# A change to a kernel

A Trainium2 kernel in raw Bass. Each change is traced through the code before it is run; then its result is given, and at the end why.

## The inputs

From the reference program:

~~~python
kernel_name = 'mk_dlrm_tower_d1_rec_r8_b2b877'
~~~

The reference program's inputs, by name, type and shape:

~~~text
dense_ctx: float32 [512, 16]
ids: int32 [512, 32]
tbl_0: float32 [125000, 16]
tbl_1: float32 [1250, 16]
tbl_2: float32 [125000, 16]
tbl_3: float32 [125000, 16]
tbl_4: float32 [1250, 16]
tbl_5: float32 [12500, 16]
tbl_6: float32 [1250, 16]
tbl_7: float32 [1000, 16]
tbl_8: float32 [12500, 16]
tbl_9: float32 [125000, 16]
tbl_10: float32 [1000, 16]
tbl_11: float32 [125000, 16]
tbl_12: float32 [12500, 16]
tbl_13: float32 [1000, 16]
tbl_14: float32 [1000, 16]
tbl_15: float32 [1000, 16]
tbl_16: float32 [1250, 16]
tbl_17: float32 [12500, 16]
tbl_18: float32 [125000, 16]
tbl_19: float32 [1250, 16]
tbl_20: float32 [125000, 16]
tbl_21: float32 [1000, 16]
tbl_22: float32 [1250, 16]
tbl_23: float32 [1000, 16]
tbl_24: float32 [1250, 16]
tbl_25: float32 [1250, 16]
tbl_26: float32 [1250, 16]
tbl_27: float32 [1250, 16]
tbl_28: float32 [12500, 16]
tbl_29: float32 [1000, 16]
tbl_30: float32 [1250, 16]
tbl_31: float32 [1000, 16]
W_top1: float32 [208, 512]
b_top1: float32 [512]
W_top2: float32 [512, 256]
b_top2: float32 [256]
W_top3: float32 [256, 1]
L0_rec_W0: float32 [32, 32, 64]
L0_rec_W1: float32 [32, 64, 64]
L0_rec_W2: float32 [32, 64, 64]
~~~

## The kernel

This version passes the check below.

~~~python
from contextlib import ExitStack
import numpy as np
import concourse.bass as bass
from concourse import mybir
F32 = mybir.dt.float32
I32 = mybir.dt.int32
ALU = mybir.AluOpType
ACT = mybir.ActivationFunctionType
AXIS = mybir.AxisListType
B, M, D, K = 512, 32, 16, 64
SAMPLES = [16, 24] + [32] * 6 + [24]
NP = len(SAMPLES)
START = [sum(SAMPLES[:_p]) for _p in range(NP + 1)]
C = max(SAMPLES) * D
GATHERS = [M * _n // 128 for _n in SAMPLES for _t in range(2)]
GATHERS_BEFORE = [sum(GATHERS[:_k]) for _k in range(2 * NP + 1)]
ROWS = 2 * M
DELTAS = 4
H = 32
H1, H2 = 512, 256
N1, N2 = H1 // 128, H2 // 128
EARLY = NP - 2
EARLY_COLUMNS, LATE = 2 * START[EARLY], 2 * (START[NP] - START[EARLY])
NV = 3
NZP = 3
R0_SLOTS, R1_SLOTS = 3, 3
GATHERED = 4
STAGES = [(0, 0)]
for _p in range(NP):
    STAGES.append((1, _p))
    if _p + 1 < NP:
        STAGES.append((0, _p + 1))
    if _p > 0:
        STAGES.append((2, _p - 1))
STAGES.append((2, NP - 1))
AHEAD = 2
LAYERS = [_stage for _stage in STAGES if _stage[0] > 0]
LAYERS[1:3] = [(2, 0), (1, 1)]
SELECTED = [_stage for _stage in LAYERS if _stage == (2, 0) or _stage[0] == 1 and _stage[1] < NP - 1]
BY_LOAD = [_stage for _stage in LAYERS if _stage not in SELECTED]
HALVES = 3
def pool_chunks(n, p):
    few = {(1, 0): 0, (1, 1): 0, (2, 0): 0, (2, 5): 4, (2, 6): 6, (2, 7): 6, (2, 8): 4}
    return few.get((n, p), 4 if n == 1 else 2)
def form_buffer(n, p):
    return 0 if n == 1 or p == NP - 1 else 1
def form_loads(n, p):
    return NP + 1 if (n, p) == (2, NP - 1) else p + 1
def at_once(n, p, k):
    return p > 0 and n > 0 and (n == 2 or k < 2)
def vector_units(n, p):
    if n == 0:
        return [(0, 0, 0, 4)]
    chunks = pool_chunks(n, p)
    units = [(0, 0, 0, 4), (0, 1, 0, 4), (1, 0, 0, 4 - max(0, chunks - 4))]
    if chunks < 4:
        units.append((1, 1, 0, 4 - chunks))
    return units
def pool_units(n, p):
    if n == 0:
        return []
    chunks = pool_chunks(n, p)
    first = 4 - min(4, chunks)
    units = [(1, s, s + 2) for s in range(first, 4, 2)]
    return units + [(0, s, s + 2) for s in range(4 - max(0, chunks - 4), 4, 2)]
VECTOR_AT, POOL_BEFORE, STAGE_AT = {}, {}, {}
_w = 0
for _k, _stage in enumerate(STAGES):
    if _stage == (1, 1):
        for _u in range(AHEAD):
            VECTOR_AT[2, 0, _u] = len(VECTOR_AT)
    for _u in range(AHEAD if _stage == (2, 0) else 0, len(vector_units(*_stage))):
        VECTOR_AT[(*_stage, _u)] = len(VECTOR_AT)
    POOL_BEFORE[_stage], STAGE_AT[_stage] = _w, _k
    _w += len(pool_units(*_stage))
def pool_after_q(stage, q):
    last = [k for k, unit in enumerate(pool_units(*stage)) if unit[0] == q]
    return POOL_BEFORE[stage] + last[-1] + 1 if last else None
def vector_after(stage):
    return VECTOR_AT[(*stage, len(vector_units(*stage)) - 1)] + 1
def pool_after(stage):
    return POOL_BEFORE[stage] + len(pool_units(*stage))
def build(nc, table, ids, base, w0, w0_mirror, not_twice, w12, select, dense, w_top1, b_top1, w_top2, b_top2, w_top3,
          out):
    x0_dram = nc.dram_tensor("x0_rows", (NP, 2, ROWS * C), F32).ap()
    with ExitStack() as ctx:
        def sb(name, shape, dt=F32):
            return ctx.enter_context(nc.sbuf_tensor(name, shape, dt))
        def sem(name):
            return ctx.enter_context(nc.semaphore(name))
        ids_all = sb("ids_all", [128, GATHERS_BEFORE[-1]], I32)
        table_base = sb("table_base", [128, GATHERS_BEFORE[-1]], I32)
        row_index = sb("row_index", [128, GATHERS_BEFORE[-1]], I32)
        gathered_rows = sb("gathered_rows", [128, GATHERED, max(GATHERS), D])
        h_form = sb("h_form", [128, 2, C])
        r0_forms = sb("r0_forms", [128, R0_SLOTS, 2, 4, C])
        r1_forms = sb("r1_forms", [128, R1_SLOTS, 2, 4, C])
        xj1_forms = [sb(f"xj1_forms{k}", [128, 2, C]) for k in range(2)]
        z_vector = sb("z_vector", [128, NV, 2, 4, C])
        z_pool = sb("z_pool", [128, NZP, 2, 2, C])
        z_square = sb("z_square", [128, 2, C])
        xj0_form = sb("xj0_form", [128, 2, C])
        w0_sb = sb("w0_sb", [128, 5, K])
        w0_extra = sb("w0_extra", [128, 4, K])
        fold_mask = sb("fold_mask", [128, 1])
        w12_sb = sb("w12_sb", [128, 2, 2, 8, K])
        select_sb = sb("select_sb", [128, 128])
        x_sb = [sb(f"x{n + 1}_sb", [128, C]) for n in range(3)]
        d_sums = sb("d_sums", [128, 3, B // 2])
        w_top1_sb = sb("w_top1_sb", [128, 2, H1])
        w_top2_sb = sb("w_top2_sb", [128, N1, H2])
        w_top3_sb = sb("w_top3_sb", [128, N2])
        b_top1_sb = sb("b_top1_sb", [128, N1])
        b_top2_sb = sb("b_top2_sb", [128, N2])
        spare = r0_forms[:, (NP - 3) % R0_SLOTS].rearrange("p t s c -> p (t s c)")
        spare_at = [0]
        def from_spare(columns):
            at = spare_at[0]
            spare_at[0] += columns
            return spare[:, at:at + columns]
        top_in = {pairs: from_spare(4 * (START[pairs[1]] - START[pairs[0]])).rearrange("p (f t c) -> p f t c", f=2, t=2)
                  for pairs in ((0, EARLY), (EARLY, NP))}
        hidden1 = from_spare(N1 * EARLY_COLUMNS).rearrange("p (k c) -> p k c", k=N1)
        hidden2 = from_spare(N2 * EARLY_COLUMNS).rearrange("p (k c) -> p k c", k=N2)
        late1 = from_spare(N1 * LATE).rearrange("p (k c) -> p k c", k=N1)
        late2 = from_spare(N2 * LATE).rearrange("p (k c) -> p k c", k=N2)
        xj0_last = z_square
        y_sb = h_form[0:1, 0].rearrange("o (t b) -> o t b", t=2)
        left = ctx.enter_context(nc.psum_tensor("left", [128, 2, 2, C], F32))
        result = [ctx.enter_context(nc.psum_tensor(f"result{n}", [128, C], F32)) for n in range(3)]
        y_psum = ctx.enter_context(nc.psum_tensor("y_psum", [128, B], F32))
        early_banks = [y_psum, result[0]]
        late1_psum = [left[:, 0, t, 0:2 * LATE].rearrange("p (k c) -> p k c", c=LATE) for t in range(2)]
        late2_psum = [left[:, 1, t] for t in range(2)]
        late3_psum = result[1]
        ids_loaded = sem("ids_loaded")
        w0_loaded = sem("w0_loaded")
        w12_loaded = sem("w12_loaded")
        select_loaded = sem("select_loaded")
        top_loaded = sem("top_loaded")
        w0_folded = sem("w0_folded")
        index_ready = sem("index_ready")
        rows_gathered = [[sem(f"rows_gathered_p{p}_t{t}") for t in range(2)] for p in range(NP)]
        xj0_loaded = [sem(f"xj0_loaded_t{t}") for t in range(2)]
        xj0_last_loaded = [sem(f"xj0_last_loaded_t{t}") for t in range(2)]
        left0_copied = sem("left0_copied")
        x0_stored = [[sem(f"x0_stored_p{p}_t{t}") for t in range(2)] for p in range(NP)]
        h_loaded = [sem(f"h_loaded_t{t}") for t in range(2)]
        r0_loaded = [[sem(f"r0_loaded_{k}_t{t}") for t in range(2)] for k in range(R0_SLOTS)]
        r1_loaded = [[sem(f"r1_loaded_{k}_t{t}") for t in range(2)] for k in range(R1_SLOTS)]
        xj1_loaded = [[sem(f"xj1_loaded{k}_t{t}") for t in range(2)] for k in range(2)]
        selected = sem("selected")
        left_copied = sem("left_copied")
        z_vector_ready = sem("z_vector_ready")
        z_vector_used = sem("z_vector_used")
        z_half_ready = sem("z_half_ready")
        z_pool_ready = sem("z_pool_ready")
        z_pool_used = sem("z_pool_used")
        z_square_ready = sem("z_square_ready")
        z_square_used = sem("z_square_used")
        x_ready = [sem(f"x{n + 1}_ready") for n in range(3)]
        x_summed = [sem(f"x{n + 1}_summed") for n in range(3)]
        early_in_ready = sem("early_in_ready")
        early_summed = sem("early_summed")
        early_ready = sem("early_ready")
        late_in_ready = sem("late_in_ready")
        late1_summed = sem("late1_summed")
        late2_summed = sem("late2_summed")
        late3_summed = sem("late3_summed")
        late1_by_scalar = sem("late1_by_scalar")
        late1_by_vector = sem("late1_by_vector")
        late2_by_scalar = sem("late2_by_scalar")
        late2_by_vector = sem("late2_by_vector")
        y_ready = sem("y_ready")
        y_stored = sem("y_stored")
        block = ctx.enter_context(nc.Block())
        def columns(p):
            return SAMPLES[p] * D
        def r_form(q, p, t):
            forms = r0_forms[:, p % R0_SLOTS, t] if q == 0 else r1_forms[:, p % R1_SLOTS, t]
            return forms.rearrange("p s c -> p (s c)")[:, 0:4 * columns(p)].rearrange("p (s c) -> p s c", s=4)
        def r_forms(q, p):
            forms = r0_forms[:, p % R0_SLOTS] if q == 0 else r1_forms[:, p % R1_SLOTS]
            return forms.rearrange("p t s c -> p t (s c)")[:, :, 0:4 * columns(p)].rearrange(
                "p t (s c) -> p t s c", s=4)
        def x0_rows(p, t):
            return x0_dram[p, t, 0:ROWS * columns(p)].rearrange("(r c) -> r c", r=ROWS)
        def result_of(n, p):
            return result[1] if (n, p) == (2, NP - 1) else result[n]
        def left_copies(stage, t):
            return 2 * STAGE_AT[stage] + t + 1
        @block.sync
        def _(sp):
            def store_x0(p, t):
                gathers = GATHERS[2 * p + t]
                sp.wait_ge(rows_gathered[p][t], 16 * gathers)
                for copy in range(2):
                    rows = x0_dram[p, t, M * copy * columns(p):M * (copy + 1) * columns(p)]
                    sp.dma_start(rows.rearrange("(g r d) -> r g d", r=128, d=D),
                                 gathered_rows[:, (2 * p + t) % GATHERED, 0:gathers]
                                 ).then_inc(x0_stored[p][t], 16)
            def load_h(p, t):
                sp.wait_ge(x0_stored[p][t], 32)
                if p > 0:
                    sp.wait_ge(left_copied, left_copies((0, p - 1), t))
                    sp.wait_ge(z_square_ready, 2 * (p - 1) + t + 1)
                sp.dma_start(h_form[:, t, 0:columns(p)],
                             x0_rows(p, t)[0:H].unsqueeze(1).broadcast_to([H, DELTAS, columns(p)])
                             ).then_inc(h_loaded[t], 16)
            def rotated(p, t, q):
                rows, width = x0_dram[p, t], columns(p)
                return bass.AP(tensor=rows.tensor, offset=rows.offset + (16 * q + 1) * width,
                               ap=[[width, H], [4 * width, DELTAS], [1, 4 * width]])
            def load_r0(p, t):
                if p >= R0_SLOTS:
                    sp.wait_ge(z_vector_ready, 2 * vector_after((2, p - R0_SLOTS)))
                    for n in (1, 2):
                        if pool_after_q((n, p - R0_SLOTS), 0):
                            sp.wait_ge(z_pool_ready, 2 * pool_after_q((n, p - R0_SLOTS), 0))
                sp.dma_start(r_form(0, p, t).rearrange("p s c -> p (s c)"), rotated(p, t, 0)
                             ).then_inc(r0_loaded[p % R0_SLOTS][t], 16)
            def load_r1(p, t):
                if p >= R1_SLOTS:
                    sp.wait_ge(z_vector_ready, 2 * vector_after((2, p - R1_SLOTS)))
                    sp.wait_ge(z_pool_ready, 2 * pool_after((2, p - R1_SLOTS)))
                sp.dma_start(r_form(1, p, t).rearrange("p s c -> p (s c)"), rotated(p, t, 1)
                             ).then_inc(r1_loaded[p % R1_SLOTS][t], 16)
            def load_top():
                sp.dma_start(w_top1_sb[:, 0], w_top1[0:128]).then_inc(top_loaded, 16)
                sp.dma_start(w_top1_sb[0:K + D, 1], w_top1[128:128 + K + D]).then_inc(top_loaded, 16)
                sp.dma_start(w_top2_sb[:], w_top2).then_inc(top_loaded, 16)
                sp.dma_start(w_top3_sb[:], w_top3).then_inc(top_loaded, 16)
                sp.dma_start(b_top1_sb[:], b_top1).then_inc(top_loaded, 16)
                sp.dma_start(b_top2_sb[:], b_top2).then_inc(top_loaded, 16)
            sp.dma_start(ids_all[:], ids).then_inc(ids_loaded, 16)
            for p in range(NP):
                store_x0(p, 0)
                load_h(p, 0)
                if p == 0:
                    load_r0(p, 0)
                store_x0(p, 1)
                if p > 0:
                    load_r0(p, 0)
                load_h(p, 1)
                load_r0(p, 1)
                for t in range(2):
                    load_r1(p, t)
                if p == 5:
                    load_top()
            for k, samples in enumerate((slice(0, START[EARLY]), slice(START[EARLY], B // 2))):
                sp.wait_ge(y_ready, k + 1)
                sp.dma_start(out.rearrange("(t b) o -> o t b", t=2)[:, :, samples], y_sb[:, :, samples]
                             ).then_inc(y_stored, 16)
            sp.wait_ge(y_stored, 32)
        @block.gpsimd
        def _(pool):
            rows = [(half, g) for half in range(2 * NP) for g in range(GATHERS[half])]
            def gather(first, end):
                for half, g in rows[first:end]:
                    p, t = divmod(half, 2)
                    if half >= GATHERED and g == 0:
                        before = divmod(half - GATHERED, 2)
                        pool.wait_ge(x0_stored[before[0]][before[1]], 32)
                    at = GATHERS_BEFORE[half] + g
                    nc.gpsimd.indirect_dma_start(
                        gathered_rows[:, half % GATHERED, g], None, table,
                        bass.IndirectOffsetOnAxis(ap=row_index[:, at:at + 1], axis=0)
                    ).then_inc(rows_gathered[p][t], 16)
            def products(n, p):
                for k, (q, s0, s1) in enumerate(pool_units(n, p)):
                    unit = POOL_BEFORE[n, p] + k
                    if k == 0:
                        for t in range(2):
                            pool.wait_ge(r1_loaded[p % R1_SLOTS][t], 16 * (p // R1_SLOTS + 1))
                            pool.wait_ge(r0_loaded[p % R0_SLOTS][t], 16 * (p // R0_SLOTS + 1))
                            pool.wait_ge(xj1_loaded[form_buffer(n, p)][t], 16 * form_loads(n, p))
                    if unit >= NZP:
                        pool.wait_ge(z_pool_used, unit - NZP + 1)
                    nc.gpsimd.tensor_tensor(
                        z_pool[:, unit % NZP, :, :, 0:columns(p)], r_forms(q, p)[:, :, s0:s1],
                        xj1_forms[form_buffer(n, p)][:, :, 0:columns(p)].unsqueeze(2).broadcast_to(
                            [128, 2, s1 - s0, columns(p)]), ALU.mult
                    ).then_inc(z_pool_ready, 2)
            pool.wait_ge(ids_loaded, 32)
            nc.gpsimd.tensor_tensor(row_index[:], ids_all[:], table_base[:], ALU.add).then_inc(index_ready, 1)
            pool.wait_ge(index_ready, 1)
            gather(0, GATHERS_BEFORE[4])
            for p, used in ((2, VECTOR_AT[1, 0, 1]), (3, VECTOR_AT[1, 1, 0])):
                pool.wait_ge(selected, SELECTED.index((1, p - 2)) + 1)
                for k in range(4):
                    gather(GATHERS_BEFORE[2 * p] + 4 * k, GATHERS_BEFORE[2 * p] + 4 * k + 4)
                    pool.wait_ge(z_vector_used, used + k)
            first = GATHERS_BEFORE[8]
            gather(first, first + 4)
            first += 4
            for n, p in STAGES:
                if pool_units(n, p):
                    products(n, p)
                    gathers = 4 if (n, p) == (1, 2) else 8
                    gather(first, first + gathers)
                    first += gathers
        @block.scalar
        def _(act):
            def left_free(stage, t):
                at = STAGE_AT[stage]
                if at > 0:
                    act.wait_ge(z_vector_ready, 2 * vector_after(STAGES[at - 1]) - 1 + t)
            def copy_h(p):
                for t in range(2):
                    act.wait_ge(h_loaded[t], 16 * (p + 1))
                    left_free((0, p), t)
                    h_rows = h_form[:, t, 0:columns(p)]
                    nc.scalar.activation(left[:, 1, t, 0:columns(p)], h_rows, ACT.Copy).then_inc(left_copied, 1)
                    if p > 0:
                        act.wait_ge(z_square_used, p)
                    nc.scalar.activation(z_square[:, t, 0:columns(p)], h_rows, ACT.Square).then_inc(z_square_ready, 1)
            def copy_xj1(n, p):
                for t in range(2):
                    act.wait_ge(xj1_loaded[form_buffer(n, p)][t], 16 * form_loads(n, p))
                    left_free((n, p), t)
                    nc.scalar.activation(left[:, 1, t, 0:columns(p)],
                                         xj1_forms[form_buffer(n, p)][:, t, 0:columns(p)], ACT.Copy
                                         ).then_inc(left_copied, 1)
            def relu(n, p):
                act.wait_ge(z_vector_used, vector_after((n, p)))
                if p > 0:
                    act.wait_ge(x_summed[n], p)
                    if n < 2:
                        if (n + 1, p - 1) in SELECTED:
                            act.wait_ge(selected, SELECTED.index((n + 1, p - 1)) + 1)
                        for t in range(2):
                            if n == 1 and p > 1:
                                act.wait_ge(xj0_loaded[t], 16 * (p - 1))
                            act.wait_ge(xj1_loaded[n][t], 16 * p)
                nc.scalar.activation(x_sb[n][:, 0:columns(p)], result_of(n, p)[:, 0:columns(p)], ACT.Relu
                                     ).then_inc(x_ready[n], 1)
            def sum_d(n, p, copied):
                act.wait_ge(x_ready[n], p + 1)
                for b in range(SAMPLES[p]):
                    rows = slice(D * b, D * b + D)
                    done = nc.scalar.activation(copied[:, rows], x_sb[n][:, rows], ACT.Copy,
                                                accum_out=d_sums[:, n, START[p] + b:START[p] + b + 1])
                done.then_inc(x_summed[n], 1)
            def load_xj1(n, p):
                act.wait_ge(x_ready[n - 1], p + 1)
                buffer = form_buffer(n, p)
                if form_loads(n, p) > 1:
                    before = (1, NP - 1) if (n, p) == (2, NP - 1) else (n, p - 1)
                    act.wait_ge(left_copied, left_copies(before, 1))
                    act.wait_ge(z_pool_ready, 2 * pool_after(before))
                for t in range(2):
                    rows = x_sb[n - 1][K * t + H:K * t + K, 0:columns(p)]
                    act.dma_start(xj1_forms[buffer][:, t, 0:columns(p)],
                                  rows.unsqueeze(1).broadcast_to([H, DELTAS, columns(p)])
                                  ).then_inc(xj1_loaded[buffer][t], 16)
            def load_xj0(n, p):
                act.wait_ge(x_ready[n - 1], p + 1)
                if n == 1:
                    act.wait_ge(z_square_used, NP)
                elif p > 1:
                    act.wait_ge(left0_copied, 2 * BY_LOAD.index((2, p - 1)) + 2)
                for t in range(2):
                    rows = x_sb[n - 1][K * t:K * t + H, 0:columns(p)]
                    home, loaded = (xj0_form, xj0_loaded) if n == 2 else (xj0_last, xj0_last_loaded)
                    act.dma_start(home[:, t, 0:columns(p)], rows.unsqueeze(1).broadcast_to([H, DELTAS, columns(p)])
                                  ).then_inc(loaded[t], 16)
            def copy_xj0(n, p):
                before = LAYERS[LAYERS.index((n, p)) - 1]
                for t in range(2):
                    if n == 2:
                        act.wait_ge(xj0_loaded[t], 16 * p)
                    else:
                        act.wait_ge(xj0_last_loaded[t], 16)
                    act.wait_ge(z_vector_ready, 2 * VECTOR_AT[(*before, 1)] + 1 + t)
                    home = xj0_form if n == 2 else xj0_last
                    nc.scalar.activation(left[:, 0, t, 0:columns(p)], home[:, t, 0:columns(p)], ACT.Copy
                                         ).then_inc(left0_copied, 1)
            def top_block(n, t, pairs, ready):
                samples = slice(START[pairs[0]], START[pairs[1]])
                nc.scalar.activation(top_in[pairs][K * (n % 2):K * (n % 2) + K, n // 2, t],
                                     d_sums[K * t:K * t + K, n, samples], ACT.Copy).then_inc(ready, 1)
            def y_out(pairs, bank):
                first, end = START[pairs[0]], START[pairs[1]]
                nc.scalar.activation(y_sb[:, :, first:end],
                                     bank[0:1, 0:2 * (end - first)].rearrange("o (t b) -> o t b", t=2),
                                     ACT.Copy).then_inc(y_ready, 1)
            def early_inputs():
                for n in range(3):
                    act.wait_ge(x_summed[n], EARLY)
                    for t in range(2):
                        top_block(n, t, (0, EARLY), early_in_ready)
            def early(k):
                act.wait_ge(early_summed, k + 1)
                bank = early_banks[k % 2]
                if k < N1:
                    nc.scalar.activation(hidden1[:, k], bank[:, 0:EARLY_COLUMNS], ACT.Relu,
                                         bias=b_top1_sb[:, k:k + 1]).then_inc(early_ready, 1)
                elif k < N1 + N2:
                    nc.scalar.activation(hidden2[:, k - N1], bank[:, 0:EARLY_COLUMNS], ACT.Relu,
                                         bias=b_top2_sb[:, k - N1:k - N1 + 1]).then_inc(early_ready, 1)
                else:
                    y_out((0, EARLY), bank)
            act.dma_start(table_base[:], base).then_inc(ids_loaded, 16)
            act.dma_start(w0_sb[:], w0).then_inc(w0_loaded, 16)
            act.dma_start(w0_extra[:], w0_mirror).then_inc(w0_loaded, 16)
            act.dma_start(fold_mask[:], not_twice).then_inc(w0_loaded, 16)
            act.dma_start(select_sb[:], select).then_inc(select_loaded, 16)
            act.dma_start(w12_sb[:], w12).then_inc(w12_loaded, 16)
            copy_h(0)
            relu(0, 0)
            load_xj1(1, 0)
            for p in range(NP - 1):
                if p < 2:
                    copy_xj1(1, p)
                if p > 1:
                    copy_xj0(2, p - 1)
                copy_h(p + 1)
                relu(1, p)
                if p > 0:
                    load_xj0(2, p)
                if p > 0:
                    copy_xj1(2, p - 1)
                relu(0, p + 1)
                if p + 1 == NP - 1:
                    load_xj0(1, p + 1)
                load_xj1(1, p + 1)
                if p + 1 == NP - 1:
                    copy_xj0(1, p + 1)
                if p > 1:
                    sum_d(2, p - 2, x_sb[2])
                if p > 0:
                    copy_xj1(1, p + 1)
                    if p + 1 < NP - 1:
                        if p > 1:
                            act.wait_ge(x_summed[2], p - 1)
                        sum_d(0, p + 1, x_sb[2])
                        act.wait_ge(x_summed[0], p + 2)
                    relu(2, p - 1)
                load_xj1(2, p)
            last = NP - 1
            copy_xj0(2, last - 1)
            act.wait_ge(z_vector_ready, 2 * vector_after((2, EARLY - 1)))
            act.wait_ge(z_pool_ready, 2 * pool_after((2, EARLY - 1)))
            for pairs in top_in:
                act.dma_start(top_in[pairs][K:K + D, 1], dense[:, :, START[pairs[0]]:START[pairs[1]]]
                              ).then_inc(top_loaded, 16)
            early_inputs()
            copy_xj1(2, last - 1)
            relu(1, last)
            load_xj0(2, last)
            load_xj1(2, last)
            act.wait_ge(top_loaded, 16 * 8)
            early(0)
            copy_xj0(2, last)
            for k in range(1, N1):
                early(k)
            copy_xj1(2, last)
            relu(2, last - 1)
            for n in range(2):
                act.wait_ge(x_summed[n], NP)
                for t in range(2):
                    top_block(n, t, (EARLY, NP), late_in_ready)
            for k in range(N1, N1 + N2):
                early(k)
            relu(2, last)
            act.wait_ge(x_summed[2], NP)
            top_block(2, 0, (EARLY, NP), late_in_ready)
            early(N1 + N2)
            act.wait_ge(late1_summed, 1)
            for k in range(N1 // 2):
                nc.scalar.activation(late1[:, k], late1_psum[0][:, k], ACT.Relu,
                                     bias=b_top1_sb[:, k:k + 1]).then_inc(late1_by_scalar, 1)
            act.wait_ge(late2_summed, 1)
            nc.scalar.activation(late2[:, 0], late2_psum[0][:, 0:LATE], ACT.Relu,
                                 bias=b_top2_sb[:, 0:1]).then_inc(late2_by_scalar, 1)
            act.wait_ge(late3_summed, 1)
            y_out((EARLY, NP), late3_psum)
        @block.vector
        def _(dve):
            def sum_d(n, p):
                dve.wait_ge(x_ready[n], p + 1)
                nc.vector.tensor_reduce(d_sums[:, n, START[p]:START[p + 1]],
                                        x_sb[n][:, 0:columns(p)].rearrange("p (b d) -> p b d", d=D),
                                        AXIS.X, ALU.add).then_inc(x_summed[n], 1)
            def products(n, p, k):
                j, q, s0, s1 = vector_units(n, p)[k]
                unit = VECTOR_AT[n, p, k]
                bank = 1 if n == 0 else j
                def inputs(t):
                    if n == 0:
                        dve.wait_ge(r0_loaded[p % R0_SLOTS][t], 16 * (p // R0_SLOTS + 1))
                    if n == 1 and k == 1:
                        dve.wait_ge(r1_loaded[p % R1_SLOTS][t], 16 * (p // R1_SLOTS + 1))
                    if bank == 1:
                        dve.wait_ge(left_copied, left_copies((n, p), t))
                    elif k == 0 and (n, p) in SELECTED:
                        dve.wait_ge(selected, SELECTED.index((n, p)) + 1)
                    elif k == 0:
                        dve.wait_ge(left0_copied, 2 * BY_LOAD.index((n, p)) + t + 1)
                if unit >= NV:
                    dve.wait_ge(z_vector_used, unit - NV + 1)
                if at_once(n, p, k):
                    for t in range(2):
                        inputs(t)
                    nc.vector.tensor_tensor(
                        z_vector[:, unit % NV, :, 0:s1 - s0, 0:columns(p)],
                        left[:, bank, :, 0:columns(p)].unsqueeze(2).broadcast_to([128, 2, s1 - s0, columns(p)]),
                        r_forms(q, p)[:, :, s0:s1], ALU.mult).then_inc(z_vector_ready, 2)
                    return
                def product(t, first, end):
                    return nc.vector.tensor_tensor(
                        z_vector[:, unit % NV, t, first - s0:end - s0, 0:columns(p)],
                        left[:, bank, t, 0:columns(p)].unsqueeze(1).broadcast_to([128, end - first, columns(p)]),
                        r_form(q, p, t)[:, first:end], ALU.mult)
                for t in range(2):
                    inputs(t)
                    if n == 0 and p < HALVES and t == 1:
                        product(t, s0, s0 + 2).then_inc(z_half_ready, 1)
                        product(t, s0 + 2, s1).then_inc(z_vector_ready, 1)
                    else:
                        product(t, s0, s1).then_inc(z_vector_ready, 1)
            dve.wait_ge(w0_loaded, 48)
            nc.vector.tensor_tensor(w0_sb[:, 0:3], w0_sb[:, 0:3], w0_extra[:, 0:3], ALU.add).then_inc(w0_folded, 1)
            nc.vector.scalar_tensor_tensor(w0_sb[:, 3], w0_extra[:, 3], fold_mask[:, 0:1], w0_sb[:, 3],
                                           ALU.mult, ALU.add).then_inc(w0_folded, 1)
            products(0, 0, 0)
            for p in range(NP):
                for k in range(len(vector_units(1, p))):
                    products(1, p, k)
                    if k == 1:
                        if p < 2 or p == NP - 1:
                            sum_d(0, p)
                        if p == 1:
                            sum_d(1, 0)
                        if p == NP - 1:
                            sum_d(2, p - 2)
                if p + 1 < NP:
                    products(0, p + 1, 0)
                if p == 0:
                    for k in range(AHEAD):
                        products(2, 0, k)
                else:
                    for k in range(AHEAD if p == 1 else 0, len(vector_units(2, p - 1))):
                        products(2, p - 1, k)
                        if k == (2 if p == 1 else 1):
                            sum_d(1, p)
            for k in range(len(vector_units(2, NP - 1))):
                products(2, NP - 1, k)
                if k == 1:
                    sum_d(2, NP - 2)
            sum_d(2, NP - 1)
            dve.wait_ge(x_summed[2], NP)
            nc.vector.tensor_copy(top_in[EARLY, NP][0:K, 1, 1],
                                  d_sums[K:2 * K, 2, START[EARLY]:START[NP]]).then_inc(late_in_ready, 1)
            dve.wait_ge(late1_summed, 2)
            for k in range(N1 // 2, N1):
                nc.vector.tensor_scalar(late1[:, k], late1_psum[1][:, k - N1 // 2], b_top1_sb[:, k:k + 1], 0.0,
                                        ALU.add, ALU.max).then_inc(late1_by_vector, 1)
            dve.wait_ge(late2_summed, 2)
            nc.vector.tensor_scalar(late2[:, 1], late2_psum[1][:, 0:LATE], b_top2_sb[:, 1:2], 0.0,
                                    ALU.add, ALU.max).then_inc(late2_by_vector, 1)
        @block.tensor
        def _(pe):
            def side_by_side(n, p, weights, z, first, last):
                for t in range(2):
                    done = nc.tensor.matmul(result_of(n, p)[K * t:K * t + K, 0:columns(p)], weights, z[:, t, 0:columns(p)],
                                            start=first, stop=last)
                return done
            def vector_unit(n, p, k, last=False):
                j, q, s0, s1 = vector_units(n, p)[k]
                unit = VECTOR_AT[n, p, k]
                pe.wait_ge(z_vector_ready, 2 * unit + 2)
                if k == 0 and (n, p) == (2, NP - 1):
                    pe.wait_ge(x_ready[1], NP)
                elif k == 0 and p > 0:
                    pe.wait_ge(x_ready[n], p)
                for s in range(s0, s1):
                    done = side_by_side(n, p, w12_sb[:, n - 1, j, 4 * q + s], z_vector[:, unit % NV, :, s - s0],
                                        k == 0 and s == s0, last and s == s1 - 1)
                done.then_inc(z_vector_used, 1)
            def layer0(p):
                unit = VECTOR_AT[0, p, 0]
                pe.wait_ge(z_square_ready, 2 * p + 2)
                if p > 0:
                    pe.wait_ge(x_ready[0], p)
                side_by_side(0, p, w0_sb[:, 4], z_square, True, False).then_inc(z_square_used, 1)
                if p < HALVES:
                    pe.wait_ge(z_vector_ready, 2 * unit + 1)
                    pe.wait_ge(z_half_ready, p + 1)
                for s in range(4):
                    if s == (2 if p < HALVES else 0):
                        pe.wait_ge(z_vector_ready, 2 * unit + 2)
                    done = side_by_side(0, p, w0_sb[:, s], z_vector[:, unit % NV, :, s], False, s == 3)
                done.then_inc(z_vector_used, 1)
            def pool_part(n, p):
                for k, (q, s0, s1) in enumerate(pool_units(n, p)):
                    unit = POOL_BEFORE[n, p] + k
                    pe.wait_ge(z_pool_ready, 2 * unit + 2)
                    for s in range(s0, s1):
                        done = side_by_side(n, p, w12_sb[:, n - 1, 1, 4 * q + s], z_pool[:, unit % NZP, :, s - s0],
                                            False, False)
                    done.then_inc(z_pool_used, 1)
            def select(n, p):
                pe.wait_ge(x_ready[n - 1], p + 1)
                at = LAYERS.index((n, p))
                if at > 0:
                    pe.wait_ge(z_vector_ready, 2 * (VECTOR_AT[(*LAYERS[at - 1], 1)] + 1))
                for t in range(2):
                    done = nc.tensor.matmul(left[:, 0, t, 0:columns(p)], select_sb[K * t:K * t + K],
                                            x_sb[n - 1][K * t:K * t + K, 0:columns(p)], start=True, stop=True)
                done.then_inc(selected, 1)
            def early(k):
                if k == 0:
                    pe.wait_ge(top_loaded, 16 * 8)
                    pe.wait_ge(early_in_ready, 6)
                if k == 1:
                    pe.wait_ge(x_ready[0], NP)
                if k >= 2:
                    pe.wait_ge(early_ready, k - 1)
                bank = early_banks[k % 2]
                if k < N1:
                    for half, rows in enumerate((128, K + D)):
                        done = nc.tensor.matmul(
                            bank[:, 0:EARLY_COLUMNS], w_top1_sb[0:rows, half, 128 * k:128 * k + 128],
                            top_in[0, EARLY][0:rows, half].rearrange("p t c -> p (t c)"), start=half == 0, stop=half == 1)
                elif k < N1 + N2:
                    pe.wait_ge(early_ready, N1)
                    for n in range(N1):
                        done = nc.tensor.matmul(
                            bank[:, 0:EARLY_COLUMNS], w_top2_sb[:, n, 128 * (k - N1):128 * (k - N1) + 128],
                            hidden1[:, n], start=n == 0, stop=n == N1 - 1)
                else:
                    pe.wait_ge(early_ready, N1 + N2)
                    for n in range(N2):
                        done = nc.tensor.matmul(bank[0:1, 0:EARLY_COLUMNS], w_top3_sb[:, n:n + 1],
                                                hidden2[:, n], start=n == 0, stop=n == N2 - 1)
                done.then_inc(early_summed, 1)
            def layer(n, p, after={}):
                units = len(vector_units(n, p))
                for k in range(units):
                    if k == 2:
                        pool_part(n, p)
                        for step in after.get("pool", ()):
                            step()
                    vector_unit(n, p, k, k == units - 1)
                    for step in after.get(k, ()):
                        step()
            def busy(count, bank=y_psum):
                for _ in range(count):
                    nc.tensor.matmul(bank[0:K, 0:4 * K], w0_sb[:, 0], w12_sb[:, 0, 0, 0:4], start=True, stop=True)
            pe.wait_ge(w0_loaded, 48)
            pe.wait_ge(w0_folded, 2)
            pe.wait_ge(w12_loaded, 16)
            pe.wait_ge(x0_stored[0][1], 32)
            busy(10)
            layer0(0)
            pe.wait_ge(select_loaded, 16)
            select(1, 0)
            busy(4)
            for p in range(NP - 1):
                layer(1, p)
                if p == 0:
                    select(2, 0)
                layer0(p + 1)
                if p == 0:
                    select(1, 1)
                    for k in range(AHEAD):
                        vector_unit(2, 0, k)
                elif p == 1:
                    vector_unit(2, 0, 2)
                    select(1, 2)
                    vector_unit(2, 0, 3, True)
                else:
                    layer(2, p - 1, {0: [lambda: select(1, p + 1)]} if (1, p + 1) in SELECTED else {})
            def late_top1(half):
                pe.wait_ge(late_in_ready, 4 if half == 0 else 6)
                rows = 128 if half == 0 else K + D
                for k in range(N1):
                    done = nc.tensor.matmul(
                        late1_psum[k // 2][:, k % 2], w_top1_sb[0:rows, half, 128 * k:128 * k + 128],
                        top_in[EARLY, NP][0:rows, half].rearrange("p t c -> p (t c)"), start=half == 0 and k % 2 == 0,
                        stop=half == 1 and k % 2 == 1)
                    if half == 1 and k % 2:
                        done.then_inc(late1_summed, 1)
            last = NP - 1
            layer(1, last)
            early(0)
            layer(2, last - 1, {0: [lambda: early(1)], 1: [lambda: early(2)],
                                "pool": [lambda: early(3)]})
            layer(2, last, {0: [lambda: early(N1)], 1: [lambda: early(N1 + 1)], "pool": [lambda: late_top1(0)]})
            early(N1 + N2)
            late_top1(1)
            for m in range(N2):
                for k in range(N1):
                    if k < N1 // 2:
                        pe.wait_ge(late1_by_scalar, k + 1)
                    else:
                        pe.wait_ge(late1_by_vector, k - N1 // 2 + 1)
                    done = nc.tensor.matmul(late2_psum[m][:, 0:LATE], w_top2_sb[:, k, 128 * m:128 * m + 128],
                                            late1[:, k], start=k == 0, stop=k == N1 - 1)
                done.then_inc(late2_summed, 1)
            pe.wait_ge(late2_by_scalar, 1)
            nc.tensor.matmul(late3_psum[0:1, 0:LATE], w_top3_sb[:, 0:1], late2[:, 0], start=True, stop=False)
            pe.wait_ge(late2_by_vector, 1)
            nc.tensor.matmul(late3_psum[0:1, 0:LATE], w_top3_sb[:, 1:2], late2[:, 1],
                             start=False, stop=True).then_inc(late3_summed, 1)
def kernel(**inputs):
    import concourse.bacc as bacc
    from concourse.bass_utils import run_bass_kernel_spmd
    a = {name: np.asarray(x) for name, x in inputs.items()}
    tables = [a[f"tbl_{m}"] for m in range(M)]
    starts = np.cumsum([0] + [t.shape[0] for t in tables[:-1]]).astype(np.int32)
    ids, base = [], []
    for p in range(NP):
        for t in range(2):
            first, gathers = B // 2 * t + START[p], GATHERS[2 * p + t]
            rows = a["ids"][first:first + SAMPLES[p]].T.reshape(gathers, 128)
            ids.append(rows.T)
            base.append(np.repeat(starts, SAMPLES[p]).reshape(gathers, 128).T)
    ids, base = np.concatenate(ids, axis=1), np.concatenate(base, axis=1)
    h, d = np.arange(128) // DELTAS, np.arange(128) % DELTAS
    q, s = np.arange(8) // 4, np.arange(8) % 4
    m = (h[:, None] + 16 * q + 4 * d[:, None] + s + 1) % M
    w0 = a["L0_rec_W0"]
    plain, mirror = w0[m[:, 0:4], h[:, None]], w0[h[:, None], m[:, 0:4]]
    squares = np.zeros((128, 1, K), w0.dtype)
    squares[0::DELTAS, 0] = w0[np.arange(M), np.arange(M)]
    not_twice = (d != DELTAS - 1).astype(np.float32).reshape(128, 1)
    w12 = np.stack([np.stack([w[m, H * j + h[:, None]] for j in range(2)], axis=1)
                    for w in (a["L0_rec_W1"], a["L0_rec_W2"])], axis=1)
    select = np.tile((np.arange(K)[:, None] == h).astype(np.float32), (2, 1))
    dense = a["dense_ctx"].reshape(2, B // 2, D).transpose(2, 0, 1)
    arrays = {
        "table": np.concatenate(tables, axis=0), "ids": ids, "base": base,
        "w0": np.concatenate([plain, squares], axis=1), "w0_mirror": mirror, "not_twice": not_twice,
        "w12": w12, "select": select, "dense": dense,
        "w_top1": a["W_top1"], "b_top1": a["b_top1"].reshape(N1, 128).T,
        "w_top2": a["W_top2"].reshape(N1, 128, H2).transpose(1, 0, 2),
        "b_top2": a["b_top2"].reshape(N2, 128).T,
        "w_top3": a["W_top3"].reshape(N2, 128).T,
    }
    arrays = {name: np.ascontiguousarray(x) for name, x in arrays.items()}
    nc = bacc.Bacc("TRN2", target_bir_lowering=False, num_devices=1, dynamic_dma_scratch_size=4096)
    ins = [nc.dram_tensor(name, x.shape, mybir.dt.from_np(x.dtype), kind="ExternalInput").ap()
           for name, x in arrays.items()]
    out = nc.dram_tensor("y", (B, 1), F32, kind="ExternalOutput").ap()
    build(nc, *ins, out)
    return run_bass_kernel_spmd(nc, [arrays], core_ids=[0]).results[0]["y"]
~~~

## The check

Each version is built for the chip and then run in the instruction-level simulator with its race detector on. The run must end, and the outputs must be finite and agree with the reference within bounds. A version can fail by a data race, a semaphore race, a deadlock, NaN or inf, wrong values, a read of memory that it has not written, or a refusal by the build. The simulator fills memory that was never written with NaN and refuses most reads of bytes that still belong to an earlier tile.

## Change 1, to the kernel above

~~~diff
--- before.py
+++ after.py
@@ -36,7 +36,7 @@
 AHEAD = 2
 LAYERS = [_stage for _stage in STAGES if _stage[0] > 0]
 LAYERS[1:3] = [(2, 0), (1, 1)]
-SELECTED = [_stage for _stage in LAYERS if _stage == (2, 0) or _stage[0] == 1 and _stage[1] < NP - 1]
+SELECTED = [_stage for _stage in LAYERS if _stage == (2, 0) or _stage[0] == 1 and _stage[1] < 3]
 BY_LOAD = [_stage for _stage in LAYERS if _stage not in SELECTED]
 HALVES = 3
 def pool_chunks(n, p):
@@ -124,7 +124,6 @@
         hidden2 = from_spare(N2 * EARLY_COLUMNS).rearrange("p (k c) -> p k c", k=N2)
         late1 = from_spare(N1 * LATE).rearrange("p (k c) -> p k c", k=N1)
         late2 = from_spare(N2 * LATE).rearrange("p (k c) -> p k c", k=N2)
-        xj0_last = z_square
         y_sb = h_form[0:1, 0].rearrange("o (t b) -> o t b", t=2)
         left = ctx.enter_context(nc.psum_tensor("left", [128, 2, 2, C], F32))
         result = [ctx.enter_context(nc.psum_tensor(f"result{n}", [128, C], F32)) for n in range(3)]
@@ -142,7 +141,6 @@
         index_ready = sem("index_ready")
         rows_gathered = [[sem(f"rows_gathered_p{p}_t{t}") for t in range(2)] for p in range(NP)]
         xj0_loaded = [sem(f"xj0_loaded_t{t}") for t in range(2)]
-        xj0_last_loaded = [sem(f"xj0_last_loaded_t{t}") for t in range(2)]
         left0_copied = sem("left0_copied")
         x0_stored = [[sem(f"x0_stored_p{p}_t{t}") for t in range(2)] for p in range(NP)]
         h_loaded = [sem(f"h_loaded_t{t}") for t in range(2)]
@@ -329,18 +327,32 @@
                         if (n + 1, p - 1) in SELECTED:
                             act.wait_ge(selected, SELECTED.index((n + 1, p - 1)) + 1)
                         for t in range(2):
-                            if n == 1 and p > 1:
-                                act.wait_ge(xj0_loaded[t], 16 * (p - 1))
+                            if (n + 1, p - 1) in BY_LOAD:
+                                act.wait_ge(xj0_loaded[t], 16 * (BY_LOAD.index((n + 1, p - 1)) + 1))
                             act.wait_ge(xj1_loaded[n][t], 16 * p)
                 nc.scalar.activation(x_sb[n][:, 0:columns(p)], result_of(n, p)[:, 0:columns(p)], ACT.Relu
                                      ).then_inc(x_ready[n], 1)
-            def sum_d(n, p, copied):
-                act.wait_ge(x_ready[n], p + 1)
+            def sum_x1(p, part):
+                act.wait_ge(x_ready[0], p + 1)
+                if p > 2:
+                    act.wait_ge(x_summed[2], p - 2)
+                for b in range(SAMPLES[p] * part // 2, SAMPLES[p] * (part + 1) // 2):
+                    rows = slice(D * b, D * b + D)
+                    done = nc.scalar.activation(x_sb[2][:, rows], x_sb[0][:, rows], ACT.Copy,
+                                                accum_out=d_sums[:, 0, START[p] + b:START[p] + b + 1])
+                if part == 1:
+                    done.then_inc(x_summed[0], 1)
+            def relu_x3(p):
+                act.wait_ge(z_vector_used, vector_after((2, p)))
+                if p > 0:
+                    act.wait_ge(x_summed[2], p)
+                if 2 <= p + 2 <= NP - 2:
+                    act.wait_ge(x_summed[0], p + 3)
                 for b in range(SAMPLES[p]):
                     rows = slice(D * b, D * b + D)
-                    done = nc.scalar.activation(copied[:, rows], x_sb[n][:, rows], ACT.Copy,
-                                                accum_out=d_sums[:, n, START[p] + b:START[p] + b + 1])
-                done.then_inc(x_summed[n], 1)
+                    done = nc.scalar.activation(x_sb[2][:, rows], result[2][:, rows], ACT.Relu,
+                                                accum_out=d_sums[:, 2, START[p] + b:START[p] + b + 1])
+                done.then_inc(x_summed[2], 1)
             def load_xj1(n, p):
                 act.wait_ge(x_ready[n - 1], p + 1)
                 buffer = form_buffer(n, p)
@@ -355,25 +367,20 @@
                                   ).then_inc(xj1_loaded[buffer][t], 16)
             def load_xj0(n, p):
                 act.wait_ge(x_ready[n - 1], p + 1)
-                if n == 1:
-                    act.wait_ge(z_square_used, NP)
-                elif p > 1:
-                    act.wait_ge(left0_copied, 2 * BY_LOAD.index((2, p - 1)) + 2)
+                load = BY_LOAD.index((n, p))
+                if load > 0:
+                    act.wait_ge(left0_copied, 2 * load)
                 for t in range(2):
                     rows = x_sb[n - 1][K * t:K * t + H, 0:columns(p)]
-                    home, loaded = (xj0_form, xj0_loaded) if n == 2 else (xj0_last, xj0_last_loaded)
-                    act.dma_start(home[:, t, 0:columns(p)], rows.unsqueeze(1).broadcast_to([H, DELTAS, columns(p)])
-                                  ).then_inc(loaded[t], 16)
+                    act.dma_start(xj0_form[:, t, 0:columns(p)],
+                                  rows.unsqueeze(1).broadcast_to([H, DELTAS, columns(p)])
+                                  ).then_inc(xj0_loaded[t], 16)
             def copy_xj0(n, p):
                 before = LAYERS[LAYERS.index((n, p)) - 1]
                 for t in range(2):
-                    if n == 2:
-                        act.wait_ge(xj0_loaded[t], 16 * p)
-                    else:
-                        act.wait_ge(xj0_last_loaded[t], 16)
+                    act.wait_ge(xj0_loaded[t], 16 * (BY_LOAD.index((n, p)) + 1))
                     act.wait_ge(z_vector_ready, 2 * VECTOR_AT[(*before, 1)] + 1 + t)
-                    home = xj0_form if n == 2 else xj0_last
-                    nc.scalar.activation(left[:, 0, t, 0:columns(p)], home[:, t, 0:columns(p)], ACT.Copy
+                    nc.scalar.activation(left[:, 0, t, 0:columns(p)], xj0_form[:, t, 0:columns(p)], ACT.Copy
                                          ).then_inc(left0_copied, 1)
             def top_block(n, t, pairs, ready):
                 samples = slice(START[pairs[0]], START[pairs[1]])
@@ -416,27 +423,25 @@
                     copy_xj0(2, p - 1)
                 copy_h(p + 1)
                 relu(1, p)
-                if p > 0:
+                if p > 0 and (1, p + 1) in SELECTED:
                     load_xj0(2, p)
                 if p > 0:
                     copy_xj1(2, p - 1)
                 relu(0, p + 1)
-                if p + 1 == NP - 1:
+                if (1, p + 1) in BY_LOAD:
                     load_xj0(1, p + 1)
                 load_xj1(1, p + 1)
-                if p + 1 == NP - 1:
+                if 2 <= p + 1 < NP - 1:
+                    sum_x1(p + 1, 0)
+                if (1, p + 1) in BY_LOAD:
                     copy_xj0(1, p + 1)
-                if p > 1:
-                    sum_d(2, p - 2, x_sb[2])
+                    load_xj0(2, p)
+                if 2 <= p + 1 < NP - 1:
+                    sum_x1(p + 1, 1)
+                load_xj1(2, p)
                 if p > 0:
                     copy_xj1(1, p + 1)
-                    if p + 1 < NP - 1:
-                        if p > 1:
-                            act.wait_ge(x_summed[2], p - 1)
-                        sum_d(0, p + 1, x_sb[2])
-                        act.wait_ge(x_summed[0], p + 2)
-                    relu(2, p - 1)
-                load_xj1(2, p)
+                    relu_x3(p - 1)
             last = NP - 1
             copy_xj0(2, last - 1)
             act.wait_ge(z_vector_ready, 2 * vector_after((2, EARLY - 1)))
@@ -478,7 +483,7 @@
         @block.vector
         def _(dve):
             def sum_d(n, p):
-                dve.wait_ge(x_ready[n], p + 1)
+                dve.wait_ge(x_ready[n], p + 1 if n < 2 else p - EARLY + 1)
                 nc.vector.tensor_reduce(d_sums[:, n, START[p]:START[p + 1]],
                                         x_sb[n][:, 0:columns(p)].rearrange("p (b d) -> p b d", d=D),
                                         AXIS.X, ALU.add).then_inc(x_summed[n], 1)
@@ -573,7 +578,7 @@
                 if k == 0 and (n, p) == (2, NP - 1):
                     pe.wait_ge(x_ready[1], NP)
                 elif k == 0 and p > 0:
-                    pe.wait_ge(x_ready[n], p)
+                    pe.wait_ge(x_ready[1] if n == 1 else x_summed[2], p)
                 for s in range(s0, s1):
                     done = side_by_side(n, p, w12_sb[:, n - 1, j, 4 * q + s], z_vector[:, unit % NV, :, s - s0],
                                         k == 0 and s == s0, last and s == s1 - 1)
~~~

### Trace

1. Hunks in order.
 - `SELECTED` shrinks to (1,0), (2,0), (1,1), (1,2); `BY_LOAD` grows.
 - `xj0_last` and `xj0_last_loaded` go.
 - `relu` waits on `xj0_loaded` through `BY_LOAD`.
 - `sum_d` on ScalarE becomes `sum_x1` (two parts, scratch `x_sb[2]`) and `relu_x3` (Relu with accumulator, increments `x_summed[2]`, not `x_ready[2]`).
 - `load_xj0` and `copy_xj0` use `xj0_form` alone.
 - The ScalarE loop is reordered: `load_xj1(2, p)` moves ahead of `copy_xj1(1, p+1)`.
 - The DVE `sum_d` wait becomes `p - EARLY + 1` for n=2.
 - PE waits `x_summed[2]` for layer 2.

2. Lists. STAGES: (0,0),(1,0),(0,1),(1,1),(0,2),(2,0),(1,2),(0,3),(2,1),(1,3),(0,4),(2,2),...,(1,8),(2,7),(2,8). LAYERS: (1,0),(2,0),(1,1),(1,2),(2,1),(1,3),(2,2),(1,4),(2,3),...,(1,8),(2,7),(2,8). BY_LOAD: (2,1)0,(1,3)1,(2,2)2,(1,4)3,(2,3)4,(1,5)5,(2,4)6,(1,6)7,(2,5)8,(1,7)9,(2,6)10,(1,8)11,(2,7)12,(2,8)13.

3. ScalarE order of loads and copies.
 - p=1: (1,2) is selected, so `load_xj0(2,1)` comes early, load 0.
 - p=2: `copy_xj0(2,1)`; (1,3) is in BY_LOAD: `load_xj0(1,3)` load 1 needs `left0_copied` 2, given by `copy_xj0(2,1)`. Then `copy_xj0(1,3)`, then `load_xj0(2,2)` load 2 needs 4.
 - p=3: `copy_xj0(2,2)`, load (1,4) needs 6.
 - p=7: copy (2,6), load (1,8) index 11 needs 22 (11 copies before), copy (1,8), load (2,7) index 12.
 - Tail: copy (2,7), load (2,8) index 13 needs 26, copy (2,8).
 The order matches the indices, and every DMA waits for its predecessor's copies. Each load's semaphore value 16·(i+1) has one DMA in flight per t, since the copy waited for the last one.

4. Width of `xj0_form`: (1,8) is 24·16=384 columns, (2,7) 512; the form is [128,2,512]. Each copy reads only what its load wrote.

5. `relu` waits. relu(0,p+1) overwrites `x_sb[0]`, read by load or select of (1,p). For p+1=4: (1,3) is BY_LOAD index 1, `xj0_loaded` 32, issued in the previous iteration. relu(1,p) overwrites `x_sb[1]`, read by (2,p-1): index 0 for p=2, 16; for p=3, index 2, 48, and `load_xj0(2,2)` was issued at p=2. Both also wait `xj1_loaded[n]` 16p: relu(1,p) waits `xj1_loaded[1]`, loaded by `load_xj1(2,p-1)`, issued the previous iteration. For relu(1,8): index of (2,7)=12, value 208, 13 loads issued before. The (2,8) xj1 load goes to buffer 0, after relu(1,8). Nothing is unissued.

6. `x_sb[0]` readers by ScalarE: `sum_x1(p+1)` signals `x_summed[0]` at part 1; relu(0,p+2) waits `x_summed[0]` ≥ p+2. DVE sums p=0,1 (values 1,2), sum_x1 for 2..7 gives 3..8, DVE sum for 8 gives 9. `p == NP - 1` DVE `sum_d(0,8)` waits `x_ready[0]` 9. Is its increment ordered after ScalarE's? relu(0,8) waits `x_summed[0]` 8, so yes. `sum_x1(2)` against DVE sums 0,1: relu(0,2) waits 2, ordered.

7. `x_summed[2]` order. relu_x3(p-1) for p=1..7 gives relu_x3(0..6): values 1..7. The tail keeps `relu(2, last - 1)`, n=2, p=7: waits `x_summed[2]` 7, increments `x_ready[2]` to 1. DVE `sum_d(2, 7)` waits 7−7+1=1; `relu(2, 8)` waits `x_summed[2]` 8, `x_ready[2]` 2; DVE waits 2.
 But the DVE program still holds, in the p loop, `if p == NP - 1: sum_d(2, p - 2)`: no hunk shows it removed. It runs `sum_d(2, 6)` with wait 6−7+1=0.

8. What does that leftover do? It sits in layer (1,8), k=1, on DVE. `dve.wait_ge(x_ready[2], 0)` is met at once. It reads `x_sb[2][:, 0:512]`, writes `d_sums[:, 2, START[6]:START[7]]` and increments `x_summed[2]`. Meanwhile ScalarE's `relu_x3(6)` (p=7) writes `x_sb[2]` and the same `d_sums` columns and increments `x_summed[2]`. In the old code this call did the job for the missing `sum_d(2, 6)`, since ScalarE summed (2,p-2) for p=2..7, i.e. 0..5. Now relu_x3 covers 0..6, so the increment is doubled: final count is 7+1+2=10 rather than 9.

9. Is it ordered by another line? DVE at (1,8), k=1 waits `left_copied` for (1,8) at k=1 (unit j=1, bank 1): `copy_xj1(1,8)` is issued just before `relu_x3(6)` on ScalarE. `sum_d` is placed after `products(1,8,1)`. So DVE reaches it just after `copy_xj1(1,8)` and products finish, while ScalarE begins `relu_x3(6)`. That waits `z_vector_used` for (2,6), `x_summed[2]` 6, and for p=6, `2 <= 8 <= 7` false. Its 32 activations overlap DVE's reduce with no semaphore. Products at_once take about two thousand elements or more and more, but no ordering either way exists: DVE waits nothing from `x_ready[2]`, and no `x_summed[2]`.
 Could `z_vector_used` give order? relu_x3(6) waits on PE having used (2,6)'s units, earlier on DVE than (1,8). It gives no order against the reduce. So both write `d_sums` columns START[6]..START[7] and DVE reads `x_sb[2]` that ScalarE writes: a race.

10. Does the semaphore also break? `x_summed[2]` receives from ScalarE (the 7th) and DVE (stray) unordered. PE's layer(2,7), k=0 waits `x_summed[2]` ≥ 7, which may be met by the stray with six ScalarE increments before. That is a semaphore race as well, and then PE could start `result[2]` while ScalarE still reads it. The `relu(2,7)` wait 7 on ScalarE is also affected.

11. Which is met first? The stray reduce starts as an access against ScalarE's writes; the increment comes at its end. The data conflict is at the reduce's start or at its first overlapped write; the mixed-wait conflict is seen when the wait on 7 is evaluated, by PE layer (2,7), later.

12. Remaining places, briefly. `sum_x1` writes `x_sb[2]` scratch while relu_x3 is on ScalarE too: `x_summed[2]` p-2 orders them, and relu_x3(p) waits `x_summed[0]` p+3 (p=5: 8, issued at p+1=7, before relu_x3(5)? relu_x3(5) runs at p=6, where `sum_x1(7,1)` ran). For relu_x3(0) at p=1: x_summed[0] 3 from sum_x1(2), same iteration, earlier. No stall. `relu_x3` reads `result[2]` in fp32 PSUM with Relu, legal. `early_inputs` waits `x_summed[2]` 7 also, and can be met by the stray. `load_xj1(2,p)` before `copy_xj1(1,p+1)`: it waits `left_copied` of (2,p-1), issued already, and Pool (2,p-1) products; Pool (2,p-1) follows (1,p) and needs nothing later from ScalarE. No cycle. `copy_xj0(1,p+1)` waits DVE at (2,p-1) unit 1, whose inputs `copy_xj1(2,p-1)` and `copy_xj0(2,p-1)` are earlier. No cycle.

13. Weighing. The ring of loads and copies closes. The decisive point is the unremoved DVE `sum_d(2, p - 2)` at `p == NP - 1`, whose wait has become ≥ 0. It is present on every schedule and touches `x_sb[2]` and `d_sums` unordered with `relu_x3(6)`. A race detector should name the data race first, with the `x_summed[2]` mixture next.

Verdict before the run: it fails with a data race (chance of passing: 4 in 100).

### Result

The version failed with a data race.

~~~text
RaceCondition: Single-core race (core 0)
WRITE(x3_sb) without proper synchronization with prior op READ(x3_sb) which is DVE instruction #105, but this WRITE is only synchronized with DVE instructions through #101.
Prior Instruction I-2144 : DVE TensorReduce wait:S[x3_ready]>=0 out=[dt.float32@d_sums_set+680:[[768, 128], [1, 32]]] in=[dt.float32@x3_sb_set:[[512, 128], [16, 32], [1, 16]]] op=AluOpType.add axis=AxisListType.X  update:S[x3_summed]++1
Current Instruction I-1714 : ACT Activation wait:S[x3_summed]>=6 out=[dt.float32@x3_sb_set:[[512, 128], [1, 16]], dt.float32@d_sums_set+680:[[768, 128], [1, 1]]] in=[dt.float32@result2_set:[[512, 128], [1, 16]], 0, 1, 0] func=ActivationFunctionType.Relu 
~~~

## Trying a fix

Steps 7 to 9 found this fault: I-2144, waiting `x3_ready` >= 0, is the leftover DVE `sum_d(2, 6)`; I-1714, waiting `x3_summed` >= 6, is `relu_x3(6)`, writing the same `d_sums` offset 680 (512 + START[6] = 168). The repair here removes that duplicate call, increment included.

~~~diff
--- before.py
+++ after.py
@@ -538,6 +538,4 @@
                         if p == 1:
                             sum_d(1, 0)
-                        if p == NP - 1:
-                            sum_d(2, p - 2)
                 if p + 1 < NP:
                     products(0, p + 1, 0)
~~~

With the call gone, `relu_x3` alone sums parts 0 to 6, and DVE sums 7 and 8 at `x_ready[2]` 1 and 2. `x_summed[2]` then rises 7 + 2 = 9, which matches NP, and every wait for 7 counts ScalarE increments only. The remaining risk is a fault hidden behind the first one in the shared `xj0_form` ring or the scratch use of `x_sb[2]`; recounting their waits shows each ordered and no cycle. Chance of passing: 90 in 100.

The patched version passed the check.

The run confirms the cause: with the DVE reduce of tile 6 gone, no second fault showed in the `xj0_form` ring or the `x_sb[2]` scratch. It does not show the stray count alone at fault, since the call's access and its increment left together; the patched version was not run on a chip. The patch cures the fault. It adds no wait and gives up no overlap or part of the change, since `relu_x3(6)` already sums that tile.

## Why change 1 failed

The rule that decides this is in the Trainium skill's architecture overview: engines run independently, and unsynchronised access to the same memory is a real hazard. Before the change, `relu(2, 6)` incremented `x_ready[2]`, DVE's reduce waited for 7, and `relu(2, 7)` waited for the reduce's count. A chip is exposed too (not run): the stray increment makes 10 in place of 9, so ScalarE's final wait for `NP` can pass before `sum_d(2, 8)`.

The trace in hindsight. The forecast before the run was right. Steps 7 to 9 decided it: the DVE reduce left in place, its wait of 0 and the missing order against `relu_x3(6)`. Step 9 is false in "at k=1 (unit j=1, bank 1)": `vector_units(1, 8)` has (0, 1, 0, 4) at k=1, so j is 0 and the bank is 0, with no `left_copied` wait. Its "DVE reaches it just after `copy_xj1(1,8)`" falls with that; k=0 waits for `left0_copied` instead, and the race stands. Step 12 repeats the slip where it counts `copy_xj1(2,p-1)` among the inputs of unit 1 of (2,p-1): that unit also reads bank 0, and the conclusion of no cycle stands. The result settles the data race as reported first. Step 10 is right that the 7th ScalarE increment and the stray one are unordered; the message does not report this. It is false that PE's wait for 7 in layer (2,7) can be met without ScalarE's 7th increment: PE first waits for unit 0 of (2,7), which DVE computes after the stray reduce and after `copy_xj0(2, 7)`, and that copy follows `relu_x3(6)` on ScalarE. So PE cannot start `result[2]` while `relu_x3(6)` reads it. `relu(2, 7)` is not affected either, since it waits for PE to have used the units of (2,7). The wait for 7 that the stray can meet early is the one in `early_inputs`, as step 12 says, and step 11 is false in placing that conflict at PE. In the patched version DVE's first increment of `x_summed[2]` is that of `sum_d(2, 7)`, which waits for `relu(2, 7)` and so follows ScalarE's seven increments.

To carry over. When a change moves the summing of some tiles to another engine, list for each tile who sums it and who increments each semaphore, including calls the diff leaves alone, and evaluate shifted wait formulas at every remaining call; a value of 0 orders nothing.
